# A change to a kernel

A Trainium2 kernel in raw Bass. Each change is traced through the code before it is run; then its result is given, and at the end why.

## The inputs

The reference program's inputs, by name, type and shape:

~~~text
x: float32 [8, 64, 256]
ctx_1024: float32 [8, 1024, 256]
mask_BxSxS2_ik1: int32 [8, 64, 1024]
L0_xattn_w_q: float32 [256, 256]
L0_xattn_w_k: float32 [256, 256]
L0_xattn_w_v: float32 [256, 256]
L0_xattn_w_o: float32 [256, 256]
L0_xattn_b_q: float32 [256]
L0_xattn_b_k: float32 [256]
L0_xattn_b_v: float32 [256]
L0_xattn_b_o: float32 [256]
L0_attn_log_dt: float32 [256, 1]
L0_attn_inv_w_real: float32 [256, 16]
L0_attn_w_imaginary: float32 [256, 16]
L0_attn_B: float32 [256, 16, 2]
L0_attn_P: float32 [1, 256, 16, 2]
L0_attn_C: float32 [256, 16, 2]
L0_attn_D: float32 [256]
L0_ffn_keys: float32 [16, 256]
L0_ffn_w1: float32 [16, 1024, 256]
L0_ffn_b1: float32 [16, 1024]
L0_ffn_w2: float32 [16, 256, 1024]
L0_ffn_b2: float32 [16, 256]
L0_ffn_rw: float32 [16, 256]
L0_ffn_rb: float32 [16]
L1_xattn_gamma: float32 [256]
L1_xattn_beta: float32 [256]
L1_attn_W_in: float32 [1024, 256]
L1_attn_W_out: float32 [256, 512]
L1_attn_W_sB: float32 [16, 512]
L1_attn_W_sC: float32 [16, 512]
L1_attn_W_sD1: float32 [128, 512]
L1_attn_W_sD2: float32 [512, 128]
L1_attn_conv_w: float32 [512, 1, 4]
L1_attn_conv_b: float32 [512]
L1_attn_A_param: float32 [512, 16]
L1_attn_D_param: float32 [512]
L1_ffn_gate_w: float32 [8, 256]
L1_ffn_wg: float32 [8, 128, 256]
L1_ffn_wu: float32 [8, 128, 256]
L1_ffn_wd: float32 [8, 256, 128]
L1_ffn_sg: float32 [128, 256]
L1_ffn_su: float32 [128, 256]
L1_ffn_sd: float32 [256, 128]
~~~

## The kernel

This version passes the check below. Parts that the changes do not touch are left out, as marked.

~~~python
from contextlib import ExitStack
import concourse.bass as bass
import numpy as np
from concourse import mybir
F32 = mybir.dt.float32
F32R = mybir.dt.float32r
I32 = mybir.dt.int32
ACT = mybir.ActivationFunctionType
ALU = mybir.AluOpType
AX = mybir.AxisListType
P = 128
B, S, D = 8, 64, 256
# ... lines 13 to 39 left out
SPREAD_AT = tuple(UNITS * i + u for i, u in ((2, 4), (3, 0), (3, 4)))
X_PIECES = (HOT, HOT + 4, 16, TILES)
GS = 2
GROUPS = NSTATE // GS
FB = 3
FW = 3 * D
EARLY_F, EARLY_HI = 7, 6
SPLIT1_AT = {GROUPS * m + g: 3 * (m - 1) + (g - 1) // 2 for m in (1, 2) for g in (1, 3, 5)}
LAYERS = 6
Q_BANKS, FIRST_BANKS = (2, 3, 5, 6), (4, 7)
KEYS_AT, VALUES_AT, NEXT_KEYS_AT = (0, 2), (1, 3, 5, 7), (4, 6)
UNITS1 = CC * GROUPS
HELD_BANKS, Y_BANK, GATE_BANK = (0, 2), 2, 3
HALVES = (slice(0, TOK // 2), slice(TOK // 2, TOK))
HALF_B = B // 2
SPLIT_ROWS = 2
A_BANKS, LOW_BANK, BC_BANK = ((2, 2, 3, 3), (4, 5, 6, 7)), 0, 1
A_FIRST = (3, 0, 1, 2)
A_SECOND = (0, 1, 3, 2)
X1_BANKS = (4, 5)
UP_BANKS, LAST_UP_BANKS, DOWN_BANKS, TURN_BANK = (0, 1, 7, 3), (0, 1, 7), (4, 5), 6
EARLY_BANKS, ROUTE_BANKS = (7, 6, 7, 7), (7, 6, 7, 6)
LOGIT_BANKS, SQUARE_BANK = (2, 4, 5, 0), 1
FRONT_BANKS, REST_BANK, BACK_BANKS = (4, 5), 6, (2, 3, 0)
FRONT = (TC - 1) * P
STACKS = D // 64
STAGE_AT, PHASE_AT, PLAN_END = 51 * 1024, 83 * 1024, 207 * 1024
def columns(widths):
    at, out = 0, {}
    for name, width in widths:
        out[name] = (at, at + width)
        at += width
    return out, at
FIRST, FIRST_W = columns([("wq", DC * 2 * D), ("bq", STACKS), ("wk", DC * D), ("bk", DC), ("wv", DC * D)])
TABLE, TABLE_W = columns([
    ("ident", P), ("quad", 4), ("pick", PAIR_W), ("before0", E0 * E0),
    ("before1", ROUTED1 * ROUTED1), ("ar", MODES), ("ai", MODES), ("cr", MODES), ("ci", MODES),
    ("alpha", B * MODES), ("beta", B * MODES), ("ones", P), ("minus_half", TC), ("minus_one", DC * MODES)])
LATER, LATER_W = columns([
    ("wo", DC * D), ("log_dt", DC), ("inv_w", DC * NSTATE), ("w_im", DC * NSTATE), ("B", DC * NSTATE * 2),
    ("P", DC * NSTATE * 2), ("C", DC * NSTATE * 2), ("D", DC), ("keys", DC * E0), ("rw", DC * E0),
    ("b1", E0 * FC), ("w_in", DC * 2 * DI), ("w_sbc", CC * 2 * NSTATE), ("w_sd1", CC * DISCR), ("w_sd2", DI),
    ("conv_w", CC * KER), ("conv_b", CC), ("a_param", CC * NSTATE), ("d_param", CC), ("w_out", CC * D),
    ("gate_w", DC * ROUTED1)])
ROWS, ROWS_W = columns([("bv", D), ("bo", D), ("gamma", D), ("beta", D), ("rb", E0)])
def part(tile, layout, name):
    a, b = layout[name]
    return tile[:, a:b]
class Order:
    def __init__(self, eng, sem):
        self.eng, self.sem, self.count = eng, sem, 0
    def mark(self, ins):
        self.count += 1
        ins.then_inc(self.sem, 1)
    def settle(self):
        self.eng.wait_ge(self.sem, self.count)
    def step(self, ins):
        self.mark(ins)
        self.settle()
def over(ap, n, axis):
    ap = ap.unsqueeze(axis)
    shape = list(ap.shape)
    shape[axis] = n
    return ap.broadcast_to(shape)
def build(nc, d, out):
    ctx = ExitStack()
    with ctx:
        names = set()
        def sem(name):
            assert name not in names
            names.add(name)
            return ctx.enter_context(nc.semaphore(name))
        base = -(-nc.sbuf_base // 64) * 64
        place = {"common": base, "stage": base + STAGE_AT, "phase": base + PHASE_AT}
        ends = {"common": place["stage"], "stage": place["phase"], "phase": base + PLAN_END}
        def sb(region, name, shape, dt=F32):
            width = int(np.prod(shape[1:])) * 4
            at = place[region]
            place[region] = at + -(-width // 64) * 64
            assert place[region] <= ends[region], (name, region, place[region] - ends[region])
            return nc.alloc_sbuf_tensor_at(name, shape, dt, offset=at)
        first = sb("common", "first", [P, FIRST_W])
        table = sb("common", "table", [P, TABLE_W])
        later = sb("common", "later", [P, LATER_W])
        rows = sb("common", "rows", [P, ROWS_W])
        b2 = sb("common", "b2", [E0, D])
        X = sb("common", "X", [P, TC, D])
        xn = sb("common", "xn", [P, TC, D])
        xnT = sb("common", "xnT", [P, DC, TOK])
        stats = sb("common", "stats", [P, TC, 6])
        moments = sb("common", "moments", [P, TC, 2])
        vareps = sb("common", "vareps", [P, TC])
        rstd = sb("common", "rstd", [P, TC])
        taps = sb("common", "taps", [P, B, DC])
        key_sum = sb("common", "key_sum", [P, DC, E0])
        key_sq = sb("common", "key_sq", [P, DC, E0])
        stat2 = sb("common", "stat2", [P, TC, 4])
        exp_a = sb("common", "exp_a", [P, CC * NSTATE])
        ident_r = sb("common", "ident_r", [P, P], F32R)
        ident = part(table, TABLE, "ident")
        ones = part(table, TABLE, "ones")
        raw_at = [place["stage"], place["stage"] + EW * 4]
        staged = [sb("stage", f"raw{k + 1}", [P, EW]) for k in range(2)]
        place["stage"] = base + STAGE_AT
        ctx_hi, ctx_lo = [], []
        for k in range(2):
            ctx_hi.append(sb("stage", f"ctx_hi{k}", [P, DC, KEYS], F32R))
            ctx_lo.append(sb("stage", f"ctx_lo{k}", [P, DC, KEYS], F32R))
        top = place["phase"]
        ctx_raw = sb("phase", "ctx_raw", [P, DC, KEYS])
        w_kv = [[sb("phase", f"w_{n}_{part_of}", [P, DC, D], F32R) for part_of in ("hi", "lo")] for n in "kv"]
        k_stack = sb("phase", "k_stack", [P, STACKS, KEYS], F32R)
        V = sb("phase", "V", [P, KC, D])
        probs = [sb("phase", f"probs{k}", [P, KEYS]) for k in range(2)]
        probsT = [sb("phase", f"probsT{k}", [P, KC, PAIRS, P]) for k in range(DC)]
        q_part = [sb("phase", f"q_{n}", [P, STACKS, TOK], F32R) for n in ("hi", "lo")]
        q_stack = [sb("phase", f"q_stack_{n}", [P, STACKS, 4, S], F32R) for n in ("hi", "lo")]
        negmax_raw = [sb("phase", f"negmax_raw{k}", [P, 1]) for k in range(2)]
        negmax = [sb("phase", f"negmax{k}", [P, 1]) for k in range(2)]
        sums = [sb("phase", f"sums{k}", [P, PAIRS]) for k in range(DC)]
        inv_sums = [sb("phase", f"inv_sums{k}", [P, PAIRS]) for k in range(DC)]
        inv_diag = sb("phase", "inv_diag", [P, PAIRS, P])
        own = sb("phase", "own", [P, 2, S])
        attn = sb("phase", "attn", [P, DC, P])
        s4 = {n: sb("phase", "s4_" + n, [P, DC * NSTATE]) for n in ("wr", "wi", "ew")}
        s4v = sb("phase", "s4_v", [P, 7, DC * NSTATE])
        s4t = sb("phase", "s4_t", [P, DC * NSTATE])
        s4g = [sb("phase", f"s4_g{k}", [P, MODES, DC * NSTATE]) for k in range(6)]
        s4p = sb("phase", "s4_p", [P, 8, MODES * DC, NSTATE])
        s4s = sb("phase", "s4_s", [P, 14, MODES, DC])
        s4dt = sb("phase", "s4_dt", [P, DC])
        s4l = [sb("phase", f"s4_l{k}", [P, B, DC, MODES]) for k in range(2)]
        place["phase"] = top
        tap_diag = sb("phase", "tap_diag", [P, DC, B, P])
        raw_at += [place["phase"] + EW * 4 * k for k in range(3)]
        raw_at = raw_at[-1:] + raw_at[:-1]
        raw = staged + [sb("phase", f"raw{k % WB}", [P, EW]) for k in range(3, WB + 1)]
        raw = raw[-1:] + raw[:-1]
        mid_at = place["phase"]
        mid_hi = [sb("phase", f"mid_hi{k}", [P, P], F32R) for k in range(HB)]
        mid_lo = [sb("phase", f"mid_lo{k}", [P, P], F32R) for k in range(HB)]
        mid = [nc.alloc_sbuf_tensor_at(f"mid{k}", [P, P], F32, offset=mid_at + k * P * 4) for k in range(HB)]
        xT = [sb("phase", f"xT{k}", [P, DC, P]) for k in range(2)]
        y_tile = [sb("phase", f"y_tile{k}", [P, D]) for k in range(YB)]
        logits = sb("phase", "logits", [P, TC, E0])
        sumsq = sb("phase", "sumsq", [P, TC])
        largest = sb("phase", "largest", [P, TC, 8])
        above = sb("phase", "above", [P, TC, E0])
        tied = sb("phase", "tied", [P, TC, E0])
        more = sb("phase", "more", [P, TC])
        rb = sb("phase", "rb", [P, E0])
        best = sb("phase", "best", [P, TC])
        gate = sb("phase", "gate", [P, TC, E0])
        gateT = sb("phase", "gateT", [E0, TC, P])
        nth = sb("phase", "nth", [P, TC, E0])
        past = sb("phase", "past", [P, E0, TOP0 - 1])
        extra = sb("phase", "extra", [P, E0])
        extra_sum = sb("phase", "extra_sum", [P, E0])
        shift = sb("phase", "shift", [P, E0])
        shifted = sb("phase", "shifted", [P, TC, E0])
        slot = sb("phase", "slot", [P, TC, E0])
        slot_f = sb("phase", "slot_f", [P, TC, TOP0])
        ended = sb("phase", "ended", [1, OVER, E0])
        owner_f = sb("phase", "owner_f", [1, OVER])
        assert place["phase"] <= top + 72 * 1024, place["phase"] - top
        place["phase"] = top + 72 * 1024
        aliased = place["phase"]
        x_rows = sb("phase", "x_rows", [P, TILES - HOT, D])
        w2_hi = [sb("phase", f"w2_hi{k}", [P, EW // 2], F32R) for k in range(2)]
        hot = [nc.alloc_sbuf_tensor_at(f"hot{i}", [P, TC, P], F32, offset=place["phase"] - (i + 1) * TC * P * 4) for i in range(HOT)]
        chosen = sb("phase", "chosen", [P, TC, TOP0, E0])
        gate_of = sb("phase", "gate_of", [P, TC, TOP0, E0])
        w2_lo = [nc.alloc_sbuf_tensor_at(f"w2_lo{k}", [P, EW // 2], F32R, offset=at + EW * 2) for k, at in enumerate(raw_at)]
# ... lines 213 to 217 left out
        place["phase"] = aliased + (X_PIECES[2] - HOT) * D * 4
        spread = [sb("phase", f"spread{k}", [P, TC, P]) for k in range(LAST)]
        place["phase"] = aliased
        y_rows = sb("phase", "y_rows", [P, TC * TOP0, D])
        place["phase"] = aliased
        squares = sb("phase", "squares", [P, TC, D])
        place["phase"] = aliased + 8 * 1024
        conv_act = sb("phase", "conv_act", [P, DC, TOK])
        place["common"], common_end = base, place["common"]
        zero = sb("common", "zero", [P, TILES * D // 8])
        inc = sb("common", "inc", [P, P])
        picked = sb("common", "picked", [P, E0, TC + 2])
        afresh = sb("common", "afresh", [P, E0, TC + 2])
        sel = sb("common", "sel", [P, TC, E0])
        passed = sb("common", "passed", [P, E0, TC + 2])
        pos = sb("common", "pos", [P, TC, E0])
        by_tile = sb("common", "by_tile", [P, E0])
        first_row = sb("common", "first_row", [P, E0])
        over_row = sb("common", "over_row", [P, E0])
        restart = sb("common", "restart", [P, TC, E0])
        earlier = sb("common", "earlier", [P, P + 1])
        slots = sb("common", "slots", [P, TC * TOP0], I32)
        owner = sb("common", "owner", [1, OVER], I32)
        gate_top = sb("common", "gate_top", [P, TC, TOP0])
        assert place["common"] <= base + FIRST_W * 4
        place["common"] = common_end
# ... lines 244 to 246 left out
        place["phase"] = top
        place["stage"] = base + STAGE_AT
        mask = [sb("phase", f"mask{k}", [P, KEYS], I32) for k in range(2)]
        ctxT2, ctxN2 = [], []
        for p in range(TC):
            ctxT2.append(sb("phase" if p else "stage", f"ctxT2{p}", [P, 2, DC, KEYS]))
            if p == TC - 1:
                mask_at = place["phase"]
                mask += [sb("phase", f"mask{q}", [P, KEYS], I32) for q in range(2, TC)]
                assert mask_at >= aliased + (X_PIECES[2] - HOT) * D * 4 and place["phase"] <= aliased + (TILES - WB + 2 - HOT) * D * 4
# ... lines 257 to 259 left out
        mask_add = [nc.alloc_sbuf_tensor_at(f"mask_add{p}", [P, KEYS], F32R, offset=(mask_at + (p - 2) * KEYS * 4 if p >= 2 else top + p * KEYS * 4))
                    for p in range(TC)]
        place["phase"] = top
        probsT2.append(sb("phase", "probsT21", [P, KC, P]))
        place["phase"] = top
        place["stage"] = base + STAGE_AT
# ... lines 266 to 272 left out
        units = {"conv": place["phase"]}
# ... lines 274 to 276 left out
        units["end"] = place["phase"]
# ... lines 278 to 282 left out
        units["stage"], units["first"], units["late"] = place["stage"], base, top
        assert place["stage"] + 3 * FW * 4 <= ends["stage"] and units["end"] + 3 * FW * 4 <= ends["phase"]
# ... lines 285 to 290 left out
        wf = [nc.alloc_sbuf_tensor_at(f"wf{n}", [P, FW], F32, offset=raw_at1[n]) for n in range(E1)]
        f_lo = [nc.alloc_sbuf_tensor_at(f"f_lo{n}", [P, FW], F32R, offset=raw_at1[n]) for n in range(E1)]
        f_hi = [nc.alloc_sbuf_tensor_at(f"f_hi{n}", [P, FW], F32R, offset=hi_at1[n]) for n in range(E1)]
        place["phase"] = top + NSTATE * TOK * 4
# ... lines 295 to 300 left out
        assert place["phase"] <= top + 2 * NSTATE * TOK * 4
        place["phase"] = unit("late", 5)
# ... lines 303 to 309 left out
        def pb(i):
            return banks[:, i, :] if isinstance(i, int) else banks[:, bass.ds(i, 1), :].rearrange("p a n -> p (a n)")
        def two(i):
            return banks[:, 2 * i:2 * i + 2, :].rearrange("p a n -> p (a n)")
        loaded = {n: sem("loaded_" + n) for n in ("x", "first", "table", "later", "rows", "b2")}
# ... lines 315 to 408 left out
        def _(sp):
# ... lines 410 to 414 left out
            sp.dma_start(later[:], d["later"]).then_inc(loaded["later"], 16)
# ... lines 416 to 498 left out
        def _(pool):
# ... lines 500 to 514 left out
            def diagonals(b, c):
# ... lines 516 to 518 left out
                nc.gpsimd.tensor_tensor(inv_diag[:], over(ident, PAIRS, 1), over(inv_sums[c][:], P, 2), ALU.mult)\
# ... lines 520 to 525 left out
            def filter_taps():
# ... lines 527 to 537 left out
                pool.wait_ge(loaded["later"], 16)
                w3 = {n: s4[n][:].rearrange("p (c n) -> p c n", c=DC) for n in s4}
                im3 = part(later, LATER, "w_im").rearrange("p (c n) -> p c n", c=DC)
# ... lines 541 to 562 left out
                pair = {n: part(later, LATER, n).rearrange("p (n two) -> p n two", two=2) for n in ("B", "C", "P")}
# ... lines 564 to 647 left out
                nc.gpsimd.tensor_tensor(taps[:, 0, :], taps[:, 0, :], part(later, LATER, "D"), add).then_inc(taps_ready, 1)
                pool.wait_ge(taps_ready, 1)
                for c in range(DC):
                    nc.gpsimd.tensor_tensor(tap_diag[:, c], over(ident, B, 1), over(taps[:, :, c], P, 2), mul).then_inc(diag_made, 1)
# ... lines 652 to 681 left out
            order.step(nc.gpsimd.tensor_copy(ident_r[:], ident))
            pool.wait_ge(x_updated, 1)
            nc.gpsimd.memset(zero[:], 0.0).then_inc(pads_ready, 1)
            keys3 = part(later, LATER, "keys").rearrange("p (c e) -> p c e", c=DC)
            rw3 = part(later, LATER, "rw").rearrange("p (c e) -> p c e", c=DC)
# ... lines 687 to 786 left out
        def _(act):
# ... lines 788 to 800 left out
            def key_piece(piece, c, half, bank=4):
                act.wait_ge(proj_done, piece)
                for g in range(2):
                    at = slice(64 * g, 64 * g + 64)
                    nc.scalar.activation(k_stack[at, DC * c + g, half * 512:(half + 1) * 512], pb(bank)[at, :], ACT.Identity,
# ... lines 806 to 840 left out
            act.wait_ge(loaded["later"], 16)
            nc.scalar.activation(s4dt[:], part(later, LATER, "log_dt"), ACT.Exp).then_inc(s4_exp, 1)
            nc.scalar.activation(s4["ew"][:], part(later, LATER, "inv_w"), ACT.Exp).then_inc(s4_exp, 1)
# ... lines 844 to 870 left out
            b1 = part(later, LATER, "b1")
# ... lines 872 to 939 left out
            def tap_first(h, m):
                act.wait_ge(ag_done, CC + m + 1 if h else (m | 1) + 1)
                nc.scalar.activation(conv_acc[:, m, HALVES[h]], a_held(h, m), ACT.Identity, scale=conv_w[:, m, KER - 1:KER],
                                     bias=part(later, LATER, "conv_b")[:, m:m + 1]).then_inc(first_tap, 1)
# ... lines 944 to 953 left out
            conv_w = part(later, LATER, "conv_w").rearrange("p (c k) -> p c k", c=CC)
# ... lines 955 to 971 left out
            nc.scalar.activation(exp_a[:], part(later, LATER, "a_param"), ACT.Exp, scale=-1.0).then_inc(expa_ready, 1)
# ... lines 973 to 976 left out
            def size_of_step(m):
                act.wait_ge(step_done, m + 1)
                nc.scalar.activation(drive[:, m, :], pb(2 + m), ACT.Abs, bias=part(later, LATER, "d_param")[:, m:m + 1])\
# ... lines 980 to 1046 left out
        def _(dve):
# ... lines 1048 to 1089 left out
            def key_piece(k_piece, c, half, bank=4):
                cols = slice(half * 512, (half + 1) * 512)
                for g in range(2):
                    at, to = slice(64 * g, 64 * g + 64), slice(64 - 64 * g, 128 - 64 * g)
                    dve.wait_ge(k_hi_ready, 2 * k_piece + (g - 1))
                    last = nc.vector.scalar_tensor_tensor(
                        k_stack[to, DC * c + g, cols], pb(bank)[at, :], bk[at, c:c + 1],
# ... lines 1097 to 1189 left out
            order.mark(nc.vector.tensor_tensor_scan(earlier[:, 1:P + 1], unit, ident, 0.0, ALU.mult, ALU.add))
# ... lines 1191 to 1308 left out
            def take_rows(i):
# ... lines 1310 to 1312 left out
                nc.vector.tensor_copy(xT[i % 2][:].rearrange("p c n -> p (c n)"), pb(TURN_BANK)[:, 0:DC * P]).then_inc(xT_ready, 1)
# ... lines 1314 to 1409 left out
            conv_w = part(later, LATER, "conv_w").rearrange("p (c k) -> p c k", c=CC)
# ... lines 1411 to 1429 left out
            d_param = part(later, LATER, "d_param")
# ... lines 1431 to 1468 left out
                        if g < SPLIT_ROWS:
                            dve.wait_ge(c_landed[g], raw_loads(2 + g) + 32)
                        else:
                            dve.wait_ge(rows_landed[g], 16)
                    if n >= 2:
                        dve.wait_ge(shown_used, n - 1)
                    nc.vector.tensor_tensor(shown[g % 2][:].rearrange("p g n -> p (g n)"), held,
                                            Cbc[:, GS * g:GS * (g + 1), :].rearrange("p g n -> p (g n)"), ALU.mult)\
                        .then_inc(shown_ready, 1)
                    if m and g == 0:
                        gated_begin(m - 1)
                    if m and g == 1:
                        gated_end(m - 1)
            gated_begin(CC - 1)
            gated_end(CC - 1)
            for h in range(2):
                dve.wait_ge(out1_done, h + 1)
                last = nc.vector.tensor_copy(X[:, 2 * h:2 * h + 2, :], pb(6 + h).rearrange("p (t n) -> p t n", t=2))
            last.then_inc(x_updated, 1)
            dve.wait_ge(x_updated, 5)
            layer_norm(6)
            token_low(6, X1_BANKS, x1_hi, x1_hi_ready, x1_lo, x1_lo_ready)
            def centre_logits():
                dve.wait_ge(logits1_done, 1)
                raw_logits = pb(6)[:, 0:TC * ROUTED1].rearrange("p (t e) -> p t e", t=TC)
                order.step(nc.vector.tensor_reduce(best1[:], raw_logits, AX.X, ALU.max))
                nc.vector.tensor_tensor(logits1[:], raw_logits, over(best1[:], ROUTED1, 2), ALU.subtract).then_inc(centred1, 1)
                nc.vector.memset(gate1[:], 1.0).then_inc(gate1_ready, 1)
            def route():
                dve.wait_ge(gate1_exp, 1)
                order.step(nc.vector.tensor_reduce(best1[:], logits1[:], AX.X, ALU.add))
                order.step(nc.vector.reciprocal(best1[:], best1[:]))
                order.step(nc.vector.tensor_tensor(logits1[:], logits1[:], over(best1[:], ROUTED1, 2), ALU.mult))
                yield from top(logits1[:], ROUTED1, "before1", TOP1, above1[:], tied1[:], rank1[:])
                dve.wait_ge(gate1_ready, 1)
                nc.vector.tensor_tensor(gate1[:, :, 0:ROUTED1], logits1[:], rank1[:], ALU.mult).then_inc(gate1_ready, 1)
                dve.wait_ge(gate1_ready, 2)
            def hidden1(n):
                k = n % FB
                dve.wait_ge(silu1_ready, n + 1)
                if n >= FB:
                    dve.wait_ge(hid_hi_ready, n - FB + 1)
                nc.vector.tensor_tensor(hid_f[k][:], act_f[k][:], pb(2 * k + 1), ALU.mult).then_inc(hid_ready, 1)
            def hidden1_low(n):
                k = n % FB
                dve.wait_ge(hid_ready, n + 1)
                dve.wait_ge(hid_hi_ready, n + 1)
                if n >= FB:
                    dve.wait_ge(down1_done, n - FB + 1)
                nc.vector.tensor_tensor(hid_lo[k][:], hid_f[k][:], hid_hi[k][:].bitcast(F32), ALU.subtract).then_inc(hid_lo_ready, 1)
            def combine1(n):
                dve.wait_ge(down1_done, n + 1)
                if n:
                    dve.wait_ge(combined1, n)
                for t in range(TC):
                    y = pb(down_bank1(n) + t // 2)[:, (t % 2) * D:(t % 2 + 1) * D]
                    last = nc.vector.scalar_tensor_tensor(X[:, t, :], y, gate1[:, t, n:n + 1], X[:, t, :], ALU.mult, ALU.add)
                    if n == E1 - 1 and t % 2:
                        last.then_inc(x_updated, 1)
                if n < E1 - 1:
                    last.then_inc(combined1, 1)
            hidden1(0)
            centre_logits()
            hidden1_low(0)
            dve.wait_ge(centred1, 1)
            hidden1(1)
            for _ in route():
                pass
            hidden1_low(1)
            for n in range(E1):
                if n + 2 < E1:
                    hidden1(n + 2)
                combine1(n)
                if n + 2 < E1:
                    hidden1_low(n + 2)
        @block.tensor
        def _(pe):
            def mm(o, lhsT, rhs, start, stop):
                return nc.tensor.matmul(o, lhsT, rhs, start=start, stop=stop)
            def weights(tile, layout, name, parts):
                return part(tile, layout, name).rearrange("p (c n) -> p c n", c=parts)
            def keep_running(bank, times):
                for _ in range(times):
                    mm(pb(bank), ident, later[:, 0:512], True, True)
            def transpose_tokens(k, tiles=range(TC), early=None, in_banks=(0, 1)):
                for t in tiles:
                    pe.wait_ge(xn_ready, norm_of(k, t))
                    for c in range(DC):
                        done = nc.tensor.transpose(pb(in_banks[c])[:, t * P:(t + 1) * P], xn[:, t, c * P:(c + 1) * P], ident)
                        if early and t == tiles[-1] and c == DC - 1:
                            done.then_inc(early, 1)
                        if t == TC - 1:
                            done.then_inc(xt_done, 1)
            pe.wait_ge(loaded["table"], 16)
            transpose_tokens(1)
            pe.wait_ge(loaded["first"], 16)
            wq = weights(first, FIRST, "wq", DC)
            pe.wait_ge(xt0_ready, 1)
            pe.wait_ge(xt1_ready, 1)
            for g in range(STACKS):
                for i in range(DC):
                    last = mm(pb(Q_BANKS[g]), wq[:, i, g * P:(g + 1) * P], xnT[:, i, :], i == 0, i == DC - 1)
                last.then_inc(q_done, 1)
            def three(o, a, b):
                passes = [(a[x][i], b[y][i]) for i in range(DC) for x, y in ((0, 0), (0, 1), (1, 0))]
                for n, (x, y) in enumerate(passes):
                    last = mm(o, x, y, n == 0, n == len(passes) - 1)
                return last
            def project_keys(piece, b, par, c, half, bank=4):
                pe.wait_ge(ctx_lo_ready, DC * b + DC)
                if not isinstance(piece, int) or piece > 2:
                    pe.wait_ge(piece_taken, 1 if isinstance(piece, int) and piece == 3 else piece - 1)
                w = [[w_kv[0][x][:, i, c * P:(c + 1) * P] for i in range(DC)] for x in range(2)]
                ctx = [[of[par][:, i, half * 512:(half + 1) * 512] for i in range(DC)] for of in (ctx_hi, ctx_lo)]
                three(pb(bank), w, ctx).then_inc(proj_done, 1)
            def project_values(piece, b, par, v):
                pe.wait_ge(piece_taken, piece - 1)
                w = [[w_kv[1][x][:, i, :] for i in range(DC)] for x in range(2)]
                for kc in (2 * v, 2 * v + 1):
                    ctx = [[of[par][:, i, kc * P:(kc + 1) * P] for i in range(DC)] for of in (ctx_hi, ctx_lo)]
                    last = three(pb(4)[:, (kc % 2) * D:(kc % 2 + 1) * D], ctx, w)
                last.then_inc(proj_done, 1)
            def turn(b, i):
                pe.wait_ge(exp_done, 8 * b + (i + 1))
                for half in range(2):
                    if not (isinstance(b, int) and b == 0 and i == 0):
                        pe.wait_ge(pt1_ready if half else pt0_ready, 8 * b + i)
                    for k in range(KC // 2):
                        kc = half * (KC // 2) + k
                        last = nc.tensor.transpose(pb(5 + half)[:, k * P:(k + 1) * P],
                                                   probs[i % 2][:, kc * P:(kc + 1) * P], ident)
                    last.then_inc(t_done, 1)
            def weigh(b, c, q):
                pe.wait_ge(piece_taken, piece_at(b, VALUES_AT[q], isinstance(b, int) and b == B - 1))
                if q == 0:
                    pe.wait_ge(pt0_ready, 8 * b + PAIRS * (c + 1))
                    pe.wait_ge(pt1_ready, 8 * b + PAIRS * (c + 1))
                    pe.wait_ge(diag_ready, DC * b + (c + 1))
                    if not (isinstance(b, int) and b == 0 and c == 0):
                        pe.wait_ge(masked_ready, DC * b + c)
                    for j in range(PAIRS):
                        mm(pb(7)[PAIR_W * j:PAIR_W * (j + 1), P:2 * P], part(table, TABLE, "pick"), inv_diag[:, j, :], True, True)
                for kc in (2 * q, 2 * q + 1):
                    for j in range(PAIRS):
                        at = c * P + PAIR_W * j
                        last = mm(pb(7)[PAIR_W * j:PAIR_W * (j + 1), 0:P], V[:, kc, at:at + PAIR_W],
                                  probsT[c][:, kc, j, :], kc == 0, kc == KC - 1)
                last.then_inc(quarter_done, 1)
            def project_out(n):
                pe.wait_ge(attn_ready, 4 * n + 4)
                wo = weights(later, LATER, "wo", DC)
                for c in range(DC):
                    last = mm(pb(7)[:, 256:512], attn[:, c, :], wo[:, c, :], c == 0, c == DC - 1)
                last.then_inc(out_done, 1)
            def project_piece(b, par, i, last):
                piece = piece_at(b, i, last)
                if i in KEYS_AT:
                    project_keys(piece, b, par, 1, KEYS_AT.index(i))
                elif i in VALUES_AT:
                    project_values(piece, b, par, VALUES_AT.index(i))
                elif not last:
                    project_keys(piece, b + 1, 1 - par, 0, NEXT_KEYS_AT.index(i))
            def batch(b, par, last, tile=None):
                later_one = not (isinstance(b, int) and b == 0)
                for i in range(8):
                    g = i // 2
                    if not later_one and i == 0:
# ... lines 1636 to 1643 left out
                    for half in range(2):
                        for n, q in enumerate(q_stack):
                            done = mm(pb(2 * (i % 2) + half), q[:, g, 2 * (i % 2):2 * (i % 2) + 2, :],
# ... lines 1647 to 1669 left out
            pe.wait_ge(loaded["later"], 16)
# ... lines 1671 to 1678 left out
            def conv_front(c):
                pe.wait_ge(diag_made, c + 3)
                for l in range(FRONT // S):
                    last = mm(pb(FRONT_BANKS[c])[:, l * S:FRONT], tap_diag[:, c, l, :], xnT[:, c, 0:FRONT - l * S], l == 0, l == FRONT // S - 1)
                last.then_inc(conv_ready, 1)
            def conv_into_rest(c, l, source, begin=False, end=False):
                a, b = max(source[0], FRONT - l * S), min(source[1], TOK - l * S)
                at = c * P - FRONT + l * S
                return mm(pb(REST_BANK)[:, a + at:b + at], tap_diag[:, c, l, :], xnT[:, c, a:b], begin, end)
# ... lines 1688 to 1690 left out
            def turn_back(tiles, bank):
                for n, t in enumerate(tiles):
                    for c in range(DC):
                        last = nc.tensor.transpose(pb(bank)[:, n * D + c * P:n * D + (c + 1) * P], conv_act[:, c, t * P:(t + 1) * P], ident)
# ... lines 1695 to 1714 left out
            def turn_tokens(k, p, banks):
                pe.wait_ge(xn_ready, norm_of(k, p))
                for c in range(DC):
                    last = nc.tensor.transpose(pb(banks[p])[:, c * P:(c + 1) * P], xn[:, p, c * P:(c + 1) * P], ident)
                last.then_inc(early_turned, 1)
            def dispatch(i):
# ... lines 1721 to 1723 left out
                for c in range(DC):
                    for t in range(TC):
                        last = mm(pb(TURN_BANK)[:, c * P:(c + 1) * P], xn[:, t, c * P:(c + 1) * P], hot[i][:, t, :], t == 0, t == TC - 1)
                last.then_inc(rows_turned, 1)
            def turn_rows(i):
# ... lines 1729 to 1734 left out
                for c in range(DC):
                    last = nc.tensor.transpose(pb(TURN_BANK)[:, c * P:(c + 1) * P], x_rows[:, i - HOT, c * P:(c + 1) * P], ident)
                last.then_inc(rows_turned, 1)
            def up(n):
                i, u = divmod(n, UNITS)
                if u == 0:
                    pe.wait_ge(raw_loaded[i % WB], 16 * (i // WB + 1))
                    pe.wait_ge(xT_ready, i + 1)
                if n >= COLD * UNITS + len(LAST_UP_BANKS):
                    pe.wait_ge(gelu_done, n - len(LAST_UP_BANKS) + 1)
                for c in range(DC):
                    at = c * F0 + u * P
                    last = mm(up_bank(n)[:, 0:P], raw[i % WB][:, at:at + P], xT[i % 2][:, c, :], c == 0, c == DC - 1)
                last.then_inc(up_done, 1)
            def down(n):
                i, u = divmod(n, UNITS)
                if plain(i):
                    pe.wait_ge(gelu_done, n + 1)
                else:
                    if u % (UNITS // 2) == 0:
                        pe.wait_ge(w2_lo_ready, w2_before + 2 * i + u // (UNITS // 2) + 1)
                    pe.wait_ge(mid_lo_ready, mid_before + n + 1)
                if u == 0 and i >= 2:
                    if i - 2 < COLD:
                        pe.wait_ge(y_taken, i - 1)
                    else:
                        pe.wait_ge(last_taken, last_before + i - 1 - COLD)
                o = pb(DOWN_BANKS[i % 2])[:, 0:D]
                if plain(i):
                    at = EW // 2 + u * D
                    passes = [(mid[n % HB][:], raw[i % WB][:, at:at + D])]
                else:
                    cols = slice(u * D, (u + 1) * D)
                    w_hi, w_lo = w2_hi[i % 2][:, cols], w2_lo[i % WB][:, cols]
                    h_hi, h_lo = mid_hi[n % HB][:], mid_lo[n % HB][:]
                    passes = [(h_hi, w_hi), (h_hi, w_lo), (h_lo, w_hi)]
                for k, (h, w) in enumerate(passes):
                    last = mm(o, h, w, u == 0 and k == 0, u == UNITS - 1 and k == len(passes) - 1)
                last.then_inc(down_done, 1)
            def count_rows():
                pe.wait_ge(sel_ready, 1)
                mm(pb(3)[:, 0:E0 * (TC + 1)], earlier[:, 0:P], picked[:, :, 1:TC + 2], True, False)
                pe.wait_ge(sel_ready, 2)
                mm(pb(3)[:, 0:E0 * (TC + 1)], ones, passed[:, :, 0:TC + 1], False, True).then_inc(counted, 1)
            def square_keys():
                pe.wait_ge(keys_ready, 2)
                for c in range(DC):
                    last = mm(pb(SQUARE_BANK)[:, 0:E0], ones, key_sq[:, c, :], c == 0, c == DC - 1)
                last.then_inc(logits_done, 1)
            def route(t):
                pe.wait_ge(early_ready, t + 1)
                for c in range(DC):
                    last = mm(pb(LOGIT_BANKS[t])[:, 0:E0], xnT[:, c, t * P:(t + 1) * P], key_sum[:, c, :], c == 0, c == DC - 1)
                last.then_inc(logits_done, 1)
            square_keys()
            turn_tokens(3, 0, ROUTE_BANKS)
            turn_tokens(3, 1, ROUTE_BANKS)
            for t in range(TC):
                route(t)
                if t + 2 < TC:
                    turn_tokens(3, t + 2, ROUTE_BANKS)
            def turn_spread(k):
                pe.wait_ge(spread_ready, share_before + k + 1)
                if k:
                    pe.wait_ge(spreadT_ready, share_before + k)
                for t in range(TC):
                    last = nc.tensor.transpose(pb(SUM_BANKS[0])[:, t * P:(t + 1) * P], spread[k][:, t, :], ident)
                last.then_inc(spread_turned, 1)
            def turn_gates():
                pe.wait_ge(spreadT_ready, share_before + LAST)
                pe.wait_ge(gate_ready, 1)
                for t in range(TC):
                    last = nc.tensor.transpose(pb(SUM_BANKS[0])[0:E0, t * P:(t + 1) * P], gate[:, t, :], ident)
                last.then_inc(gate_turned, 1)
            def sums_of(t):
                return pb(SUM_BANKS[t // 2])[:, (t % 2) * D:(t % 2 + 1) * D]
            def begin_sums():
                pe.wait_ge(gateT_ready, 1)
                pe.wait_ge(loaded["b2"], 16)
                for t in range(TC):
                    mm(sums_of(t), gateT[:, t, :], b2[:], t % 2 == 0, False)
            def add_last(k):
                pe.wait_ge(last_taken, last_before + k + 1)
                for t in range(TC):
                    done = mm(sums_of(t), spreadT[k][:, t, :], y_tile[(COLD + k) % YB][:], False, k == LAST - 1 and t % 2 == 1)
                    if k == LAST - 1 and t % 2:
                        done.then_inc(bias_done, 1)
            count_rows()
            turn_rows(0)
            for n in range(AHEAD):
                up(n)
            for n in range(TILES * UNITS):
                i, u = divmod(n, UNITS)
                if u == (0 if i + 1 < HOT else 2) and i + 1 < TILES:
                    turn_rows(i + 1)
                if n in SPREAD_AT:
                    turn_spread(SPREAD_AT.index(n))
                if i == COLD and u == 0:
                    turn_gates()
                if i == COLD and u == UNITS - 1:
                    begin_sums()
                if i > COLD and u == UNITS - 2:
                    add_last(i - 1 - COLD)
                if n + AHEAD < TILES * UNITS:
                    up(n + AHEAD)
                down(n)
            add_last(LAST - 1)
            keep_running(4, 2)
            def open_scores(p):
                k = p % 2
                pe.wait_ge(maskneg_ready, p + 1)
                if p >= 2:
                    pe.wait_ge(exp2_done, p - 1)
                for half in range(2):
                    mm(pb(2 * k + half), ident_r[:], mask_add[p][:, half * 512:(half + 1) * 512], True, False)
            def score2(p):
                k = p % 2
                pe.wait_ge(ctxT2_loaded[p], raw_loads(p + 1) + 16)
                pe.wait_ge(early_ready, TC + p + 1)
                for half in range(2):
                    for c in range(DC):
                        for b in range(2):
                            last = mm(pb(2 * k + half)[64 * b:64 * b + 64, :], xnT[:, c, p * P + S * b:p * P + S * (b + 1)],
                                      ctxT2[p][:, b, c, half * 512:(half + 1) * 512], False, c == DC - 1)
                last.then_inc(scores2_done, 1)
            def turn2(p):
                pe.wait_ge(exp2_done, p + 1)
                for half in range(2):
                    if p:
                        pe.wait_ge(right2_ready if half else left2_ready, p)
                    for j in range(KC // 2):
                        kc = half * (KC // 2) + j
                        last = nc.tensor.transpose(pb(4 + half)[:, j * P:(j + 1) * P], probs2[p % 2][:, kc * P:(kc + 1) * P], ident)
                    last.then_inc(turned2, 1)
            def mix2(p):
                pe.wait_ge(ctxN2_loaded[p], 48 if p == TC - 1 else 32)
                pe.wait_ge(left2_ready, p + 1)
                pe.wait_ge(right2_ready, p + 1)
                if p >= 2:
                    pe.wait_ge(mixed_taken, p - 1)
                for kc in range(KC):
                    for b in range(2):
                        last = mm(pb(6 + p % 2)[64 * b:64 * b + 64, 0:D], probsT2[p % 2][:, kc, S * b:S * (b + 1)], ctxN2[p][:, b, kc, :],
                                  kc == 0, kc == KC - 1)
                last.then_inc(mixed_done, 1)
            open_scores(0)
            turn_tokens(4, 0, EARLY_BANKS)
            score2(0)
            turn_tokens(4, 1, EARLY_BANKS)
            open_scores(1)
            score2(1)
            turn2(0)
            for p in range(TC):
                if p + 2 < TC:
                    turn_tokens(4, p + 2, EARLY_BANKS)
                    open_scores(p + 2)
                    score2(p + 2)
                if p + 1 < TC:
                    turn2(p + 1)
                if p == TC - 1:
                    transpose_tokens(5, range(2), early_turned)
                mix2(p)
            w_in = weights(later, LATER, "w_in", DC)
            def project_in(o, m, cols=slice(0, TOK)):
                for c in range(DC):
                    last = mm(o, w_in[:, c, m * P:(m + 1) * P], xnT[:, c, cols], c == 0, c == DC - 1)
                return last
            pe.wait_ge(early_ready, 2 * TC + DC)
            for m in range(CC):
                project_in(a_held(0, m), m, HALVES[0]).then_inc(ag_done, 1)
                if m == 1:
# ... lines 1906 to 1913 left out
            w_sd1, w_sbc = weights(later, LATER, "w_sd1", CC), weights(later, LATER, "w_sbc", CC)
            def project_low(h, m):
                pe.wait_ge(a_silu, silus(h, m))
                return mm(pb(LOW_BANK)[:, HALVES[h]], w_sd1[:, m, :], aT[:, m, HALVES[h]], silus(h, m) == CC * h + 1, silus(h, m) == CC * (h + 1))
            def project_bc(h, m):
                return mm(pb(BC_BANK)[0:2 * NSTATE, HALVES[h]], w_sbc[:, m, :], aT[:, m, HALVES[h]],
# ... lines 1920 to 1933 left out
            w_sd2 = part(later, LATER, "w_sd2")
            for m in range(CC):
                mm(pb(2 + m), w_sd2[:, m * P:(m + 1) * P], lowT[:], True, True).then_inc(step_done, 1)
# ... lines 1937 to 1943 left out
            def sum_states(m, g):
# ... lines 1945 to 1950 left out
                for s in range(GS):
                    last = mm(pb(Y_BANK), ident, shown[g % 2][:, s, :], g == 0 and s == 0, g == GROUPS - 1 and s == GS - 1)
# ... lines 1953 to 1956 left out
            w_out = weights(later, LATER, "w_out", CC).rearrange("p c n -> p (c n)")
            def project_out1(m, last):
                pe.wait_ge(gated_ready, 2 * m + 2)
                for t in range(TC):
                    done = mm(pb(6 + t // 2)[:, (t % 2) * D:(t % 2 + 1) * D], gated_sum[:, t * P:(t + 1) * P],
# ... lines 1962 to 1967 left out
            for t in range(TC):
                last = mm(pb(6 + t // 2)[:, (t % 2) * D:(t % 2 + 1) * D], ident, X[:, t, :], t % 2 == 0, False)
# ... lines 1970 to 1978 left out
            keep_running(GATE_BANK, 3)
            transpose_tokens(6, in_banks=X1_BANKS)
            keep_running(GATE_BANK, 2)
# ... lines 1982 to 1990 left out
            def down1(n):
# ... lines 1992 to 1997 left out
                for t in range(TC):
                    tok = slice(t * P, (t + 1) * P)
                    hi, lo, w_hi_, w_lo_ = hid_hi[k][:, tok], hid_lo[k][:, tok], f_hi[n][:, 2 * D:3 * D], f_lo[n][:, 2 * D:3 * D]
                    for i, (h, w) in enumerate(((hi, w_hi_), (hi, w_lo_), (lo, w_hi_))):
                        last = mm(pb(down_bank1(n) + t // 2)[:, (t % 2) * D:(t % 2 + 1) * D], h, w, i == 0, i == 2)
# ... lines 2003 to 2007 left out
            gate_w = weights(later, LATER, "gate_w", DC)
            for t in range(TC):
                for c in range(DC):
                    last = mm(pb(6)[:, t * ROUTED1:(t + 1) * ROUTED1], xnT[:, c, t * P:(t + 1) * P], gate_w[:, c, :],
# ... lines 2012 to 2018 left out
def _tables():
# ... lines 2020 to 2024 left out
    put("ident", np.eye(P))
# ... lines 2026 to 2046 left out
def _layouts(x, ctx_1024, mask_BxSxS2_ik1, **w):
# ... lines 2048 to 2066 left out
    out["later"] = side(LATER, {
# ... lines 2068 to 2098 left out
~~~

## The check

Each version is built for the chip and then run in the instruction-level simulator with its race detector on. The run must end, and the outputs must be finite and agree with the reference within bounds. A version can fail by a data race, a semaphore race, a deadlock, NaN or inf, wrong values, a read of memory that it has not written, or a refusal by the build. The simulator fills memory that was never written with NaN and refuses most reads of bytes that still belong to an earlier tile.

## Change 1, to the kernel above

~~~diff
--- before.py
+++ after.py
@@ -120,7 +120,9 @@
             return nc.alloc_sbuf_tensor_at(name, shape, dt, offset=at)
         first = sb("common", "first", [P, FIRST_W])
         table = sb("common", "table", [P, TABLE_W])
+        later_at = place["common"]
         later = sb("common", "later", [P, LATER_W])
+        later_r = nc.alloc_sbuf_tensor_at("later_r", [P, LATER_W], F32R, offset=later_at)
         rows = sb("common", "rows", [P, ROWS_W])
         b2 = sb("common", "b2", [E0, D])
         X = sb("common", "X", [P, TC, D])
@@ -1549,7 +1551,7 @@
                 return part(tile, layout, name).rearrange("p (c n) -> p c n", c=parts)
             def keep_running(bank, times):
                 for _ in range(times):
-                    mm(pb(bank), ident, later[:, 0:512], True, True)
+                    mm(pb(bank), ident_r[:], later_r[:, 0:512], True, True)
             def transpose_tokens(k, tiles=range(TC), early=None, in_banks=(0, 1)):
                 for t in tiles:
                     pe.wait_ge(xn_ready, norm_of(k, t))
~~~

### Trace

1. The hunks.
   - Hunk 1 saves `place["common"]` in `later_at` before `later` is placed. It then adds `later_r`, shape [P, LATER_W], F32R, at that offset. `place` is not advanced, so `rows`, `b2` and everything after keep their addresses.
   - Hunk 2 changes the operands of `keep_running`: stationary `ident` (F32) becomes `ident_r[:]` (F32R), and moving `later[:, 0:512]` becomes `later_r[:, 0:512]`. The banks, `True, True` and the absence of any increment stay.

2. Does `later_r` cover exactly the bytes of `later`? `sb` computes `at = place[region]` and allocates there. `later_at` is read just before that call, so both start at one address. Both element types take 4 bytes (`sb` uses `* 4` for every dtype), so the lengths match too. The start is a multiple of 64 because `base` and every step are rounded to 64. There is no growth, hence no space sum to form.

3. Are shapes legal? Stationary [128, 128], moving [128, 512], output `pb(bank)` with 512 fp32 = 2048 bytes, which is one bank. `LATER` opens with `wo`, DC * D = 2 * 256 = 512 columns, so columns 0 to 511 lie inside the tile. Both operands are now F32R. The kernel already pairs F32R with F32R in `mm(pb(2 * k + half), ident_r[:], mask_add[p]...)`, the same 128 by 512 form.

4. Who writes the new stationary operand, and is the PE behind it? The writer is Pool: `order.step(nc.gpsimd.tensor_copy(ident_r[:], ident))`. `step` marks and then waits, so Pool goes on only after the copy has completed.
   The first printed call is `keep_running(4, 2)` after `add_last(LAST - 1)`, ahead of `open_scores(0)` and its wait on `maskneg_ready`. That wait therefore cannot cover the new read. An earlier one is needed.

5. The earlier wait is `pe.wait_ge(keys_ready, 2)` in `square_keys()`, which runs before the expert loop. `keys3` and `rw3` are formed in the Pool body after the settled copy, but the increments of `keys_ready` sit in omitted lines. With the operands prepared there, Pool is the apparent source of `key_sum` and `key_sq`.
   The PE chain also passes `sel_ready`, `gateT_ready` and all of the expert loop. The inferred Pool chain puts the copy before `keep_running(4, 2)`. Calls in omitted lines, if there are any, cannot be judged.

6. Can `ident_r` be overwritten before the last calls? It lies in "common" after `exp_a`. The second use of "common" restarts at `base` and asserts `place["common"] <= base + FIRST_W * 4`, so it stays inside `first`. `ident_r`, `table` and `later` all lie beyond that. `keep_running(GATE_BANK, 3)` and `(GATE_BANK, 2)` read the same intact bytes.

7. Who writes the moving bytes? `sp.dma_start(later[:], d["later"]).then_inc(loaded["later"], 16)`, under the F32 name. The PE has `pe.wait_ge(loaded["later"], 16)` before the convolution, and the Trainium skill's DMA page says the full 16 means all data landed. The bytes are thus written and ordered, and never NaN fill.

8. Nothing writes through the name `later_r`, and no instruction rounds these bytes to F32R. Other F32R operands here (`f_lo`, `mask_add`, `w2_lo`) have their own F32R names, though their writers are mostly omitted. Could a build rule about rounded producers refuse this? The Trainium skill does not say. The separate allocation gives the operand no F32 writer under its own name. This stays the main open risk.

9. Do the values matter? Bank 4 receives `wo` through an identity with start and stop set. The next printed user of bank 4 is `turn2`, whose transposes overwrite its columns. `GATE_BANK` is 3, and its calls stand around `transpose_tokens(6, in_banks=X1_BANKS)`, where later users such as `hidden1` read banks after fresh matmul groups. Reduced precision thus reaches no output through the printed lines.

10. Does a changed duration open a bank conflict? The calls sit in the same order on the PE, write the same banks and carry no semaphore. A reader of bank 4 or 3 from before the call must be ordered already by a wait, and no wait moved. The Trainium skill's TensorE page says matmuls start and complete in program order, so an increment on a later matmul still covers these.

11. Weighing: no race, stale byte or value fault follows from the printed lines. The riskiest new access is `keep_running(4, 2)` reading `ident_r`, closed by `order.step(...)` together with `pe.wait_ge(keys_ready, 2)`, as far as the omitted increments follow Pool's order. A refusal over the unrounded `later_r` operand ranks next. The forecast is a pass, with that refusal as the chief alternative.

Verdict before the run: it passes the check (chance of passing: 57 in 100).

### Result

The version read memory that it had not written, or went out of bounds.

~~~text
RuntimeError: Attempt to read data for sbuf tensor later_r_52 (id: 9) accessed memory that's potentially conflicting with
  - later_51 (line 120, 
~~~

## Why change 1 failed

Another version passed the same check. Against the failing version:

~~~diff
--- before.py
+++ after.py
@@ -120,9 +120,7 @@
             return nc.alloc_sbuf_tensor_at(name, shape, dt, offset=at)
         first = sb("common", "first", [P, FIRST_W])
         table = sb("common", "table", [P, TABLE_W])
-        later_at = place["common"]
         later = sb("common", "later", [P, LATER_W])
-        later_r = nc.alloc_sbuf_tensor_at("later_r", [P, LATER_W], F32R, offset=later_at)
         rows = sb("common", "rows", [P, ROWS_W])
         b2 = sb("common", "b2", [E0, D])
         X = sb("common", "X", [P, TC, D])
@@ -1551,7 +1549,7 @@
                 return part(tile, layout, name).rearrange("p (c n) -> p c n", c=parts)
             def keep_running(bank, times):
                 for _ in range(times):
-                    mm(pb(bank), ident_r[:], later_r[:, 0:512], True, True)
+                    mm(pb(bank), ident, later[:, 0:512], True, True)
             def transpose_tokens(k, tiles=range(TC), early=None, in_banks=(0, 1)):
                 for t in tiles:
                     pe.wait_ge(xn_ready, norm_of(k, t))
@@ -1821,7 +1819,9 @@
                     done = mm(sums_of(t), spreadT[k][:, t, :], y_tile[(COLD + k) % YB][:], False, k == LAST - 1 and t % 2 == 1)
                     if k == LAST - 1 and t % 2:
                         done.then_inc(bias_done, 1)
+            keep_running(TURN_BANK, 2)
             count_rows()
+            keep_running(TURN_BANK, 1)
             turn_rows(0)
             for n in range(AHEAD):
                 up(n)
~~~

The message names the pair: a read through `later_r_52` meets bytes held by `later_51`. `later_at = place["common"]` followed by `sb("common", "later", ...)` and `alloc_sbuf_tensor_at("later_r", ..., offset=later_at)` puts two tensors on one address range. The only printed write is `sp.dma_start(later[:], d["later"])`, made under the name `later`. No printed line writes `later_r`.

The changed `keep_running` then reads `later_r[:, 0:512]`, 512 columns that belong to `later`. The simulator refuses the read. Which call met it first is not shown; `keep_running(4, 2)` is the first printed and so likely.

The deciding rule comes from the check's own text and the message: most reads, under a new name, of bytes that still belong to another tile are refused, whatever semaphore orders them, and this matmul's read is one of those.

Hunk 1 of the repair drops the alias and hunk 2 reads `later[:, 0:512]` again. This removes the refused access by going back to the F32 operands. Hunk 3 only adds two `keep_running(TURN_BANK, ...)` calls, which read the same F32 operands and have no part in the fault.

On a chip an address has no tensor name. The code's `pe.wait_ge(loaded["later"], 16)` and the DMA page's rule that the full 16 means landed data order the bytes, both names are 4 bytes per element at one address, and the printed product reaches no output. Only the checker objects, as far as the printed lines go; not run.

The trace in hindsight. Step 7 stopped short: its words about written and ordered bytes hold for the address, but they do not settle the check. It quotes the DMA into `later[:]`, remarks "under the F32 name", and still concludes "The bytes are thus written and ordered". It took the address to be enough and never set the write's name against the read's name.

Step 8 then states the deciding fact, "Nothing writes through the name `later_r`". It asks only whether a build rule on rounding might refuse the operand, and even counts the separate allocation in the change's favour. Step 11 repeats that no stale byte follows from the printed lines. That is false under the check, which refuses most reads of bytes that still belong to an earlier tile. The printed allocation, the single `dma_start` into `later[:]` and the new read show this before any run.

The stationary operand in steps 4 and 5 was a different case: `tensor_copy(ident_r[:], ident)` writes it under its own name. The message does not mention it. The bank and shape numbers in steps 3, 6 and 9 hold.

To carry over. When a change lays a second tensor over a live one only to read it as another dtype, look for a write under the new name before the first read. A semaphore wait on the old tensor's load orders the bytes but does not satisfy this checker's ownership rule.
